# A change to a kernel

A Trainium2 kernel in raw Bass. Each change is traced through the code before it is run; then its result is given, and at the end why.

## The kernel

This version passes the check below. Parts that the changes do not touch are left out, as marked.

~~~python
from contextlib import ExitStack
import numpy as np
import concourse.bass as bass
from concourse import mybir
F32 = mybir.dt.float32
BF16 = mybir.dt.bfloat16
I32 = mybir.dt.int32
U8 = mybir.dt.uint8
ACT = mybir.ActivationFunctionType
ALU = mybir.AluOpType
AXX = mybir.AxisListType.X
B, T, D = 16, 112, 256
S2 = 375
KD = D // 128
G = 4
GT = G * T
NG = B // G
# ... lines 18 to 26 left out
BLOCK = 14
PAIR = 2 * BLOCK
PAIRS = T // PAIR
HALF = BLOCK // 2
FAR = 2 * PAIR
AHEAD = 8
RINGS = 9
UNITS = HEADS * NG
LN_GDN, LN_MOE, LN_ATTN, LN_FFN = 0, 4, 8, 12
SIGNALS = """
const kq_w0 kq_w1 vz_w0 vz_w1 w_gdn w_x0 w_moe w_attn w_x1 w_ffn x_in0 x_in1 x_in2 x_in3 c_ident c_ba c_gdn setup_dve setup_act setup_pool out_done hidden_w0 hidden_w1
# ... lines 38 to 44 stand in the diff
logits route ex gateT_ps gateT bias bias_x expert moe_x
qk q_sb kk_sb v_ps v_sb A_S A_soft A_P A_PT_ps A_PT A_PV attn_x
w12 silu h0 h12 gelu y_ps y ffn_x
"""
def nth(unit, per, n=0):
    return unit * per + n + 1
class Box:
    pass
def p3(ap):
    return ap.rearrange("p (g t) -> p g t", g=G)
# ... lines 55 to 60 left out
def memory(nc, ctx):
# ... lines 62 to 66 left out
    k.before = sb("before", [T, T])
    k.upto = sb("upto", [T, T])
    k.minus_strict = sb("minus_strict", [T, T])
# ... lines 70 to 105 left out
    k.xT = sb("xT", [128, KD, GT])
    k.big_a = sb("big_a", [128, HT, GT])
    k.big_b = sb("big_b", [128, HT, GT])
    k.silu = sb("silu", [128, 2, GT])
    k.small = sb("small", [T, 16, G * EXPERTS])
    k.soft = sb("soft", [T, G, T])
    k.soft_max = sb("soft_max", [T, 4, G])
    k.ps = ctx.enter_context(nc.psum_tensor("ps", [128, 8, 512], F32))
    late = k.hw[1][:, :, :].rearrange("p a b -> p (a b)")
    late1 = k.hw[0][:, :, :].rearrange("p a b -> p (a b)")
    k.gdn_xT = late[:, 0:NG * KD * GT].rearrange("p (g k t) -> p g k t", g=NG, k=KD)
    spare = late[0:T, NG * KD * GT:]
    k.W0, k.W = (spare[:, n * G * DK:(n + 1) * G * DK] for n in range(2))
    k.On = k.xn[:, 0:2, :].rearrange("p a b -> p (a b)")
    k.beta_decay = k.small[:, 0:8, :].rearrange("p a b -> p (a b)").rearrange("p (n h g j) -> p n h g j", n=2, g=NG, j=G)
# ... lines 121 to 126 stand in the diff
    k.oT = k.big_b[:, 4, :]
    k.sz = [k.big_b[:, 5, :], k.big_b[:, 6, :]]
    k.NT = k.big_a[0:T, 4, :]
    k.N2 = k.big_b[0:T, 7, :]
    k.MM = k.big_a[0:T, 6, :]
    k.NI, k.TI = (k.big_a[:, 0, n * BLOCK * BLOCK:(n + 1) * BLOCK * BLOCK] for n in range(2))
    k.tri_tmp = k.big_a[:, 7, :]
    later = k.expert_w[:, :, :].rearrange("p a b -> p (a b)")
    k.DT = [spare[:, 2 * G * DK + n * B * T:2 * G * DK + (n + 1) * B * T].rearrange("p (s t) -> p s t", s=B) for n in range(2)]
# ... lines 136 to 145 stand in the diff
    k.kq_w, k.vz_w = ([w[:, p, :].rearrange("p (n k c) -> p n k c", n=2, k=KD) for p in range(2)] for w in (kq_w, vz_w))
    k.nd = nc.dram_tensor("blocks", (2, B, PAIRS, PAIR, PAIR), F32).ap()
    k.td, k.tn = (nc.dram_tensor(n, (2, 2, B, PAIRS, BLOCK, BLOCK), F32).ap() for n in ("inverses_t", "inverses"))
    k.on_d = nc.dram_tensor("joined", (2, B, PAIRS, BLOCK, BLOCK), F32).ap()
    k.ot_d = nc.dram_tensor("joined_t", (2, 2, B, PAIRS, BLOCK, HALF), F32).ap()
    taken = [0, 0]
    def room(n, where, dt=F32, parts=128):
        words = n if dt == F32 or dt == I32 else (n + 1) // 2
        words += words % 2
# ... lines 155 to 179 left out
    k.gateT = k.big_a[0:EXPERTS, 0, :]
    k.moe_xT = [k.big_a[:, 5:7, :], k.big_a[:, 1:3, :]]
    k.v_attn = k.big_a[0:T, 0:3, :].rearrange("p a b -> p (a b)")[:, 0:G * D].rearrange("p (g d) -> p g d", g=G)
    k.PTs = k.big_a[0:T, 4, :]
# ... lines 184 to 191 left out
        ins = dve.bn_stats(k.stats[:, j, :], k.x[:, first + j, :])
# ... lines 193 to 195 left out
        ins = dve.bn_aggr(k.mean_var[:, j, :], k.stats[:, j, :])
# ... lines 197 to 199 left out
def ln_dve_scale(dve, k, s, n, first):
    dve.wait_ge(s["ln_rstd"], n + 1)
    for j in range(G):
        ins = dve.tensor_scalar(k.xn[:, j, :], k.x[:, first + j, :], k.mean_var[:, j, 0:1], k.rstd[:, j:j + 1],
                                ALU.subtract, ALU.mult)
# ... lines 205 to 214 left out
        ins = pe.transpose(k.ps[:, bank, j * T:(j + 1) * T], k.xn[:, j, c * 128:(c + 1) * 128], k.ident[0:T, 0:T])
    ins.then_inc(s["lnT"], 1)
def ln_copy(eng, k, s, n, c, bank, dst, done):
    eng.wait_ge(s["lnT"], nth(n, KD, c))
    if done == "lnT_act":
        eng.activation(dst, k.ps[:, bank, 0:GT], ACT.Copy).then_inc(s[done], 1)
    else:
        eng.tensor_copy(dst, k.ps[:, bank, 0:GT]).then_inc(s[done], 1)
BATCH = 2 * G
def start_tiles(k):
    flat = k.silu[0:T, :, :].rearrange("p a b -> p (a b)")
    n = 2 * BATCH * HEADS
    gates = [flat[:, i * n:(i + 1) * n].rearrange("p (b s h) -> p b s h", b=2, s=BATCH) for i in range(4)]
    mean_var = flat[:, 4 * n:4 * n + 2 * B].rearrange("p (s c) -> p s c", c=2)
    var = flat[:, 4 * n + 2 * B:4 * n + 3 * B]
    rstd = flat[:, 4 * n + 3 * B:4 * n + 4 * B]
    stats = flat[:, 4 * n + 4 * B:4 * n + 10 * B].rearrange("p (s c) -> p s c", c=6)
    return gates, mean_var, var, rstd, stats
def start_xn(k, g):
# ... lines 234 to 240 stand in the diff
    gates, mean_var, var, rstd, stats = start_tiles(k)
    dve.wait_ge(s[f"x_in{g}"], 16)
    for q in range(G * g, G * g + G):
        ins = dve.bn_stats(stats[:, q, :], k.x[:, q, :])
    ins.then_inc(s["ln"], 1)
    dve.wait_ge(s["ln"], nth(g, 3, 0))
    for q in range(G * g, G * g + G):
        ins = dve.bn_aggr(mean_var[:, q, :], stats[:, q, :])
    ins.then_inc(s["ln"], 1)
# ... lines 250 to 252 left out
def start_dve_scale(dve, k, s, g):
    gates, mean_var, var, rstd, stats = start_tiles(k)
# ... lines 255 to 257 left out
    for j in range(G):
        q = G * g + j
        ins = dve.tensor_scalar(start_xn(k, g)[:, j, :], k.x[:, q, :], mean_var[:, q, 0:1], rstd[:, q:q + 1],
                                ALU.subtract, ALU.mult)
    ins.then_inc(s["xn"], 1)
def start_dve_gate_in(dve, k, s, b):
    (y, t1, t2, bb), _, _, _, _ = start_tiles(k)
    dve.wait_ge(s["ba_t"], 2 * b + 2)
    if b == 0:
        dve.wait_ge(s["c_ba"], 48)
    for g in (2 * b, 2 * b + 1):
        ba = k.ps[0:T, gate_bank(g), GT:GT + G * 16].rearrange("p (g c) -> p g c", g=G)
        at = slice(G * (g % 2), G * (g % 2) + G)
        dve.tensor_tensor(y[:, b, at, :], ba[:, :, HEADS:], k.dt_bias[:, :].unsqueeze(1).to_broadcast([T, G, HEADS]), ALU.add)
        ins = dve.tensor_copy(bb[:, b, at, :], ba[:, :, 0:HEADS])
    ins.then_inc(s["ba_in"], 1)
def start_dve_gate_out(dve, k, s, b):
# ... lines 275 to 278 left out
    dve.tensor_scalar(bb[:, b], bb[:, b], 1.0, None, ALU.add).then_inc(s["gates"], 1)
    dve.wait_ge(s["gates"], nth(b, 4, 0))
    dve.reciprocal(t1[:, b], bb[:, b]).then_inc(s["gates"], 1)
    dve.wait_ge(s["gates"], nth(b, 4, 1))
    dve.tensor_copy(k.gate_rows[:, 0, :, at], t1[:, b].rearrange("p s h -> p h s")).then_inc(s["gates"], 1)
    dve.wait_ge(s["setup_act"], 1)
    dve.scalar_tensor_tensor(k.gate_rows[:, 1, :, at], t2[:, b].rearrange("p s h -> p h s"), -1.0,
                             k.decay[:, :].unsqueeze(2).to_broadcast([T, HEADS, BATCH]), ALU.mult, ALU.mult).then_inc(s["gates"], 1)
def start_pool_root(pool, k, s, g):
    gates, mean_var, var, rstd, stats = start_tiles(k)
    at = slice(G * g, G * g + G)
    pool.wait_ge(s["ln"], nth(g, 3, 2))
    pool.tensor_tensor(rstd[:, at], var[:, at], k.minus_half[:, :], ALU.pow).then_inc(s["ln_rstd"], 1)
# ... lines 292 to 299 stand in the diff
        ins.then_inc(s["lnT"], 1)
# ... lines 301 to 308 stand in the diff
def start_pe_tokens(pe, k, s, g):
    pe.wait_ge(s["ba_sb"], g + 1)
    for j in range(G):
        ins = pe.transpose(k.ps[0:T, gate_bank(g), GT + j * 16:GT + (j + 1) * 16], k.gate_cols[g % 2][:, PER_SEQ[j]], k.ident[0:16, 0:16])
    ins.then_inc(s["ba_t"], 1)
def start_act_copy(act, k, s, g):
    for c, done in enumerate(("lnT_act", "lnT_dve")):
        act.wait_ge(s["lnT"], nth(g, KD, c))
        act.activation(k.gdn_xT[:, g, c, :], k.ps[:, turn_banks(g)[c], 0:GT], ACT.Copy).then_inc(s[done], 1)
def start_act_gates(act, k, s, g):
    act.wait_ge(s["ba"], g + 1)
    if g >= 2:
        act.wait_ge(s["ba_t"], g - 1)
    act.activation(k.gate_cols[g % 2], k.ps[0:16, gate_bank(g), 0:GT], ACT.Copy).then_inc(s["ba_sb"], 1)
# ... lines 323 to 331 left out
PER_SEQ = [slice(j * T, (j + 1) * T) for j in range(G)]
K_, Q_, V_, Z_ = 1, 0, 0, 1
def is_unit(u):
    return 0 <= u < UNITS
def head_due(u, left):
    return (u + left) // NG if is_unit(u + left) and (u + left) % NG == 0 else None
def key_banks(a):
    return ((2, 1), (0, 7))[a % 2 if a < AHEAD else 0]
def key_tiles(k, a):
    n = a % 2 if a < AHEAD else 0
    return k.kT[n], k.qT[n]
def invert_row(dve, k, s, h, t):
    first = (2 * (BLOCK - 1) + 1) * h + 2 * (t - 1)
    if t == 1:
        dve.wait_ge(s["ni_in"], 32 * (h + 1))
        if h:
            dve.wait_ge(s["td_w"], 32 * h)
    if first:
        dve.wait_ge(s["tri"], first)
    NI = k.NI.rearrange("p (m t) -> p t m", m=BLOCK)[:, t, 0:t]
    TI = k.TI.rearrange("p (c m) -> p c m", c=BLOCK)
    tmp = k.tri_tmp[:, 0:t * t].rearrange("p (c m) -> p c m", c=t)
    dve.tensor_tensor(tmp, NI.unsqueeze(1).to_broadcast([128, t, t]), TI[:, 0:t, 0:t], ALU.mult).then_inc(s["tri"], 1)
    dve.wait_ge(s["tri"], first + 1)
    dve.tensor_reduce(TI[:, 0:t, t], tmp, AXX, ALU.add).then_inc(s["tri"], 1)
def rows_first(dve, k, s, h):
    dve.wait_ge(s["tri"], (2 * (BLOCK - 1) + 1) * (h + 1) - 1)
    dve.tensor_copy(k.TIn.rearrange("p (t c) -> p t c", t=BLOCK),
                    k.TI.rearrange("p (c t) -> p t c", c=BLOCK)).then_inc(s["tri"], 1)
def join(eng, k, s, h, part):
    first = 5 * h
    tmp = k.pair_tmp.rearrange("p (t a b) -> p t a b", t=HALF, a=BLOCK)
    def halves(t):
        return t.rearrange("p (t a) -> p t a", t=HALF)
    def product(rows, cols):
        eng.tensor_tensor(tmp, halves(rows).unsqueeze(2).to_broadcast([128, HALF, BLOCK, BLOCK]),
                          cols.rearrange("p (a b) -> p a b", a=BLOCK).unsqueeze(1).to_broadcast([128, HALF, BLOCK, BLOCK]),
                          ALU.mult).then_inc(s["pair"], 1)
    if part == 0:
        eng.wait_ge(s["c_in"], 32 * (h + 1))
        eng.wait_ge(s["pair_in"], 64 * (h + 1))
        if h:
            eng.wait_ge(s["pair"], first)
        product(k.B_half, k.C_full)
    elif part == 1:
        eng.wait_ge(s["pair"], first + 1)
        eng.tensor_reduce(halves(k.Z_half), tmp, AXX, ALU.add).then_inc(s["pair"], 1)
    elif part == 2:
        eng.wait_ge(s["pair"], first + 2)
        product(k.Z_half, k.A_full)
    else:
        eng.wait_ge(s["pair"], first + 3)
        if h:
            eng.wait_ge(s["off_w"], 48 * h)
        eng.tensor_reduce(halves(k.E_half), tmp, AXX, ALU.add).then_inc(s["pair"], 1)
        eng.wait_ge(s["pair"], first + 4)
        eng.tensor_copy(k.Et_half.rearrange("p (s t) -> p s t", s=BLOCK),
                        k.E_half.rearrange("p (t s) -> p s t", t=HALF)).then_inc(s["pair"], 1)
def gdn_pe(pe, k, s):
    ps = k.ps
    def project(w, c_in, bank, done):
        for c in range(KD):
            ins = pe.matmul(ps[:, bank, 0:GT], w[:, c, :], c_in[:, c, :], start=(c == 0), stop=(c == KD - 1))
        ins.then_inc(s[done], 1)
    def keys(a, slot):
        h, g = a // NG, a % NG
        k_bank, q_bank = key_banks(a)
        kT, qT = key_tiles(k, a)
        earlier = a if a >= AHEAD else a - 1
        if slot == 0:
            pe.wait_ge(s[f"kq_w{h % 2}"], 16 * (h // 2 + 1))
            if earlier > 0:
                pe.wait_ge(s["N0"], earlier)
            project(k.kq_w[h % 2][:, K_], k.gdn_xT[:, g], k_bank, "proj_kq")
        elif slot == 2:
            if a == 1:
                pe.wait_ge(s["ba_in"], 1)
            if earlier > 0:
                pe.wait_ge(s["QG"], earlier)
            project(k.kq_w[h % 2][:, Q_], k.gdn_xT[:, g], q_bank, "proj_kq")
        elif slot == 4:
            pe.wait_ge(s["conv_kq"], nth(a, 6, 2))
            for c in PER_SEQ:
                ins = pe.matmul(ps[0:T, k_bank, c], kT[:, c], kT[:, c], start=True, stop=True)
            ins.then_inc(s["kk"], 1)
        elif slot == 3:
            pe.wait_ge(s["cum"], a + 1)
            if a:
                pe.wait_ge(s["gamma"], a)
            else:
                pe.wait_ge(s["ba_in"], 1)
            if a > AHEAD:
                pe.wait_ge(s["On"], a - AHEAD)
            for j, c in enumerate(PER_SEQ):
                ins = pe.matmul(ps[0:T, 6, c], k.soft[:, j, :], k.upto[:, :], start=True, stop=True)
            ins.then_inc(s["logG"], 1)
        elif slot == 10:
            pe.wait_ge(s["conv_kq"], nth(a, 6, 5))
            for c in PER_SEQ:
                ins = pe.matmul(ps[0:T, q_bank, c], kT[:, c], qT[:, c], start=True, stop=True)
            ins.then_inc(s["kq"], 1)
    def values(f, slot):
        h, g = f // NG, f % NG
        if slot == 6:
            pe.wait_ge(s[f"vz_w{h % 2}"], 16 * (h // 2 + 1))
# ... lines 437 to 440 left out
            project(k.vz_w[h % 2][:, V_], k.gdn_xT[:, g], 3, "proj_vz")
        elif slot == 8:
            if f >= 2:
                pe.wait_ge(s["gdn_x"], f - 1)
            project(k.vz_w[h % 2][:, Z_], k.gdn_xT[:, g], 4, "proj_vz")
        elif slot == 13:
            pe.wait_ge(s["conv_v"], nth(f, 3, 2))
            for j, c in enumerate(PER_SEQ):
                ins = pe.transpose(ps[0:T, 3, j * DK:(j + 1) * DK], k.vT[:, c], k.ident[:, :])
            ins.then_inc(s["vtok"], 1)
    def times(lhsT, rhs):
        for j in range(G):
            ins = pe.matmul(ps[0:T, 7, j * DK:(j + 1) * DK], lhsT(j), rhs[:, j * DK:(j + 1) * DK], start=True, stop=True)
        ins.then_inc(s["PW"], 1)
    def solve(u, slot):
        h, g = u // NG, u % NG
        if slot == 0:
            pe.wait_ge(s["N0"], u + 1)
            pe.wait_ge(s[f"dt_in{h % 2}"], 448 * (h // 2 + 1))
            if u:
                pe.wait_ge(s["M2"], u)
            for j, c in enumerate(PER_SEQ):
                ins = pe.matmul(ps[0:T, 5, c], k.Dn[h % 2][:, g * G + j, :], k.N0[u % RINGS][:, c], start=True, stop=True)
            ins.then_inc(s["Mt_ps"], 1)
        elif slot == 2:
            pe.wait_ge(s["Mt"], u + 1)
            if u >= 2:
                pe.wait_ge(s["gdn_x"], u - 1)
            for c in PER_SEQ:
                ins = pe.transpose(ps[0:T, 0, c], k.NT[:, c], k.ident[0:T, 0:T])
            ins.then_inc(s["nat_ps"], 1)
        elif slot == 3:
            pe.wait_ge(s["W0"], u + 1)
            if u:
                pe.wait_ge(s["Wd"], u)
            times(lambda j: k.NT[:, PER_SEQ[j]], k.W0)
        elif slot == 5:
            pe.wait_ge(s["nat"], u + 1)
# ... lines 479 to 481 left out
            ins.then_inc(s["M2_ps"], 1)
        elif slot == 7:
            pe.wait_ge(s["M2"], u + 1)
            pe.wait_ge(s["W"], u + 1)
            times(lambda j: k.N2[:, PER_SEQ[j]], k.W)
        elif slot == 9:
            pe.wait_ge(s["W2"], u + 1)
            times(lambda j: k.DT[h % 2][:, g * G + j, :], k.W)
    def out_of(u):
        pe.wait_ge(s["Wd"], u + 1)
        pe.wait_ge(s["QG"], u + 1)
        pe.wait_ge(s["gamma"], min(u + AHEAD + 1, UNITS))
        if u:
            pe.wait_ge(s["On"], u)
        for j, c in enumerate(PER_SEQ):
            ins = pe.matmul(ps[0:T, 6, j * DK:(j + 1) * DK], k.QG[u % RINGS][:, c], k.W[:, j * DK:(j + 1) * DK],
                            start=True, stop=True)
        ins.then_inc(s["O"], 1)
    def tail(u, slot):
        if slot == 2:
            pe.wait_ge(s["On"], u + 1)
            pe.wait_ge(s["sz"], min(u + 2, UNITS))
            for j in range(G):
                ins = pe.transpose(ps[:, 4, j * T:(j + 1) * T], k.On[:, j * DK:(j + 1) * DK], k.ident[0:T, 0:T])
            ins.then_inc(s["oT"], 1)
        elif slot == 4:
            pe.wait_ge(s["gated"], u + 1)
            pe.wait_ge(s["nat"], min(u + 2, UNITS))
            for j in range(G):
                ins = pe.matmul(ps[0:T, (0, 4)[j // 2], (j % 2) * D:(j % 2 + 1) * D], k.oT[:, j * T:(j + 1) * T],
# ... lines 512 to 532 stand in the diff
            elif a < AHEAD:
                keys(a, slot)
    for slot in range(14):
        values(0, slot)
    for u in range(UNITS):
        for slot in range(14):
            solve(u, slot)
            if is_unit(u + AHEAD):
                keys(u + AHEAD, slot)
            if is_unit(u + 1):
                values(u + 1, slot)
            if is_unit(u - 1):
# ... lines 545 to 547 left out
    for slot in range(4):
        tail(UNITS - 1, slot)
    cross_head_pe(pe, k, s, 0, 1)
    for slot in (4, 5):
        tail(UNITS - 1, slot)
def gdn_act(act, k, s):
    ps = k.ps
    def keys(a, slot):
        h = a // NG
        k_bank, q_bank = key_banks(a)
        kT, qT = key_tiles(k, a)
        if slot == 0:
            act.wait_ge(s["proj_kq"], 2 * a + 1)
            act.activation(kT, ps[:, k_bank, 0:GT], ACT.Copy, scale=k.taps[:, h, 1, TAPS - 1:TAPS]).then_inc(s["tap_kq"], 1)
        elif slot == 2:
            act.wait_ge(s["proj_kq"], 2 * a + 2)
            act.activation(qT, ps[:, q_bank, 0:GT], ACT.Copy, scale=k.taps[:, h, 0, TAPS - 1:TAPS]).then_inc(s["tap_kq"], 1)
        elif slot == 3:
            act.wait_ge(s["logG"], a + 1)
            if a:
                act.wait_ge(s["gam"], 2 * a)
            act.activation(k.gamma, ps[0:T, 6, 0:GT], ACT.Exp).then_inc(s["gamma"], 1)
    def values(f, slot):
        h = f // NG
        if slot == 6:
            act.wait_ge(s["proj_vz"], 2 * f + 1)
            act.activation(k.vT, ps[:, 3, 0:GT], ACT.Copy, scale=k.taps[:, h, 2, TAPS - 1:TAPS]).then_inc(s["tap_v"], 1)
        elif slot == 8:
            act.wait_ge(s["proj_vz"], 2 * f + 2)
            act.activation(k.zT, ps[:, 4, 0:GT], ACT.Tanh, scale=0.5).then_inc(s["tanh"], 1)
        elif slot == 13:
            act.wait_ge(s["vtok"], f + 1)
            if f:
                act.wait_ge(s["W"], f)
            act.activation(k.W0, ps[0:T, 3, 0:G * DK], ACT.Copy).then_inc(s["W0"], 1)
    def solve(u, slot):
        if slot == 2:
            act.wait_ge(s["nat_ps"], u + 1)
            if u:
                act.wait_ge(s["M2_ps"], u)
            act.activation(k.MM, ps[0:T, 0, 0:GT], ACT.Copy).then_inc(s["nat"], 1)
        elif slot == 5:
            act.wait_ge(s["M2_ps"], u + 1)
            if u:
                act.wait_ge(s["PW"], 3 * u - 1)
            act.activation(p3(k.N2)[0:FAR, :, FAR:], ps[0:FAR, 5, 0:G * FAR].rearrange("p (g t) -> p g t", g=G),
                           ACT.Copy).then_inc(s["M2"], 1)
        elif slot == 7:
            act.wait_ge(s["PW"], 3 * u + 2)
            act.activation(k.W, ps[0:T, 7, 0:G * DK], ACT.Copy).then_inc(s["W2"], 1)
        elif slot == 9:
            act.wait_ge(s["PW"], 3 * u + 3)
            act.activation(k.W, ps[0:T, 7, 0:G * DK], ACT.Copy).then_inc(s["Wd"], 1)
    def squares(u):
        act.wait_ge(s["O"], u + 1)
        for j in range(G):
            ins = act.activation(k.On[:, j * DK:(j + 1) * DK], ps[0:T, 6, j * DK:(j + 1) * DK], ACT.Square,
                                 accum_out=k.var_eps[:, j:j + 1])
# ... lines 606 to 624 stand in the diff
    for slot in range(14):
        values(0, slot)
    for u in range(UNITS):
        if u:
            squares(u - 1)
        for slot in range(14):
            solve(u, slot)
            if is_unit(u + AHEAD):
                keys(u + AHEAD, slot)
            if is_unit(u + 1):
                values(u + 1, slot)
    squares(UNITS - 1)
    cross_head_act(act, k, s, 0)
def gdn_dve(dve, k, s):
    ps = k.ps
    def other_taps(h, n, bank, dst, tapped, done, at):
        dve.wait_ge(s[tapped[0]], tapped[1])
        for i in range(1, TAPS):
            dve.scalar_tensor_tensor(p3(dst)[:, :, i:], p3(ps[:, bank, 0:GT])[:, :, 0:T - i],
                                     k.taps[:, h, n, TAPS - 1 - i:TAPS - i], p3(dst)[:, :, i:], ALU.mult, ALU.add).then_inc(s[done], 1)
# ... lines 645 to 651 stand in the diff
            other_taps(h, 1, k_bank, kT, ("tap_kq", 2 * a + 1), "conv_kq", 6 * a)
        elif slot == 3:
            other_taps(h, 0, q_bank, qT, ("tap_kq", 2 * a + 2), "conv_kq", 6 * a + 3)
        elif slot == 4:
            dve.wait_ge(s["kk"], a + 1)
            dve.wait_ge(s["gam"], nth(a, 2, 0))
            if a >= RINGS:
# ... lines 659 to 677 stand in the diff
            other_taps(h, 2, 3, k.vT, ("tap_v", f + 1), "conv_v", 3 * f)
        elif slot == 9:
            dve.wait_ge(s["tanh"], f + 1)
            dve.scalar_tensor_tensor(k.sz[f % 2], k.zT, 1.0, ps[:, 4, 0:GT], ALU.add, ALU.mult).then_inc(s["sz"], 1)
    def solve(u, slot):
        if slot == 0:
            dve.wait_ge(s["Mt_ps"], u + 1)
            if u:
                dve.wait_ge(s["M2_ps"], u)
            dve.tensor_tensor(p3(k.NT), p3(ps[0:T, 5, 0:GT]), k.off_blocks[:, :].unsqueeze(1).to_broadcast([T, G, T]),
                              ALU.mult).then_inc(s["Mt"], 1)
        elif slot == 3:
            dve.wait_ge(s["PW"], 3 * u + 1)
            if u:
                dve.wait_ge(s["O"], u)
            dve.tensor_tensor(k.W, k.W0, ps[0:T, 7, 0:G * DK], ALU.add).then_inc(s["W"], 1)
    def tail(u, slot):
        g = u % NG
        if slot == 1:
            dve.wait_ge(s["squares"], u + 1)
            dve.tensor_scalar(k.var_eps[:, :], k.var_eps[:, :], 1.0 / DK, 1e-6, ALU.mult, ALU.add).then_inc(s["o_var"], 1)
        elif slot == 2:
            dve.wait_ge(s["o_rstd"], u + 1)
            dve.tensor_tensor(four(k.On), four(ps[0:T, 6, 0:G * DK]), k.rstd[:, :].unsqueeze(2).to_broadcast([T, G, DK]),
                              ALU.mult).then_inc(s["On"], 1)
        elif slot == 3:
            dve.wait_ge(s["oT"], u + 1)
            if u == 0:
                dve.wait_ge(s["setup_dve"], 1)
            dve.scalar_tensor_tensor(k.oT, ps[:, 4, 0:GT], k.norm_w[:, 0:1], k.sz[u % 2], ALU.mult, ALU.mult).then_inc(s["gated"], 1)
        elif slot == 5:
# ... lines 709 to 712 left out
            ins.then_inc(s["gdn_x"], 1)
    early, late = {6: (1, 2, 3, 4), 11: (5, 6, 7, 8)}, {1: (9, 10), 6: (11, 12, 13)}
    def rows(h, ts):
        for t in ts:
            invert_row(dve, k, s, h, t)
        if ts and ts[-1] == BLOCK - 1:
            rows_first(dve, k, s, h)
    start_dve_stats(dve, k, s, 0)
    for g in range(1, NG):
# ... lines 722 to 736 stand in the diff
            elif a < AHEAD:
                keys(a, slot)
        if a == 2:
            dve.tensor_scalar(k.norm_w[:, :], k.norm_w[:, :], 0.5, None, ALU.mult).then_inc(s["setup_dve"], 1)
            dve.tensor_copy(p3(k.N2), k.ident[0:T, 0:T].unsqueeze(1).to_broadcast([T, G, T])).then_inc(s["n2_eye"], 1)
        if a == NG + 1:
            rows(0, range(1, BLOCK))
        elif a == NG + 2:
            for part in range(4):
                join(dve, k, s, 0, part)
    for slot in range(14):
        values(0, slot)
    for u in range(UNITS):
        h4, h3, h2 = head_due(u, 4), head_due(u, 3), head_due(u, 2)
        for slot in range(14):
            if is_unit(u - 1):
                tail(u - 1, slot)
            solve(u, slot)
            if is_unit(u + AHEAD):
                keys(u + AHEAD, slot)
            if is_unit(u + 1):
# ... lines 758 to 765 left out
    cross_head_dve(dve, k, s, 0, 1)
    for slot in range(6):
        tail(UNITS - 1, slot)
def gdn_pool(pool, k, s):
    def sums(a):
        h, g = a // NG, a % NG
        if a < NG:
            pool.wait_ge(s["gates"], 4 * (a // 2 + 1))
        if a:
# ... lines 775 to 799 stand in the diff
            sums(u + AHEAD)
        if u:
            root(u - 1)
        if h2 is not None:
            join(pool, k, s, h2, 0)
        if is_unit(u + AHEAD):
# ... lines 806 to 811 stand in the diff
    def diagonal(unit):
        h, g = unit // NG, unit % NG
        if unit % NG == 0 and h >= 2:
            sp.wait_ge(s["ni_in"], 32 * (h - 1))
            sp.wait_ge(s["c_in"], 32 * (h - 1))
        sp.wait_ge(s["N0"], unit + 1)
        for p in range(PAIRS):
            at = slice(p * PAIR, (p + 1) * PAIR)
            sp.dma_start(k.nd[h % 2, g * G:(g + 1) * G, p].rearrange("s j t -> j s t"),
                         p3(k.N0[unit % RINGS])[at, :, at]).then_inc(s[f"nd_w{h % 2}"], 16)
    def half(tile, e):
        return tile[e * B * PAIRS:(e + 1) * B * PAIRS, :]
    def square(tile):
        return tile.rearrange("q (a b) -> q a b", b=BLOCK)
    def pairs(dram):
        return dram.rearrange("s p a b -> (s p) a b")
    FIRST, SECOND = slice(0, BLOCK), slice(BLOCK, PAIR)
    def gather(h):
        sp.wait_ge(s[f"nd_w{h % 2}"], 256 * (h // 2 + 1))
        if h:
            sp.wait_ge(s["tri"], (2 * (BLOCK - 1) + 1) * h)
            sp.wait_ge(s["pair"], 5 * h)
        for e, at in enumerate((FIRST, SECOND)):
            sp.dma_start(square(half(k.NI, e)), pairs(k.nd[h % 2, :, :, at, at])).then_inc(s["ni_in"], 16)
        for e in range(2):
            sp.dma_start(square(half(k.C_full, e)), pairs(k.nd[h % 2, :, :, FIRST, SECOND])).then_inc(s["c_in"], 16)
    def exchange(h):
        sp.wait_ge(s["tri"], (2 * (BLOCK - 1) + 1) * (h + 1))
        if h >= 2:
            sp.wait_ge(s[f"dt_in{h % 2}"], 448 * (h // 2))
        for dram, tile in ((k.td, k.TI), (k.tn, k.TIn)):
            sp.dma_start(dram[h % 2].rearrange("e s p a b -> (e s p) (a b)"), tile).then_inc(s["td_w"], 16)
        sp.wait_ge(s["td_w"], 32 * (h + 1))
        if h:
            sp.wait_ge(s["pair"], 5 * h)
        for e in range(2):
            sp.dma_start(square(half(k.B_half, e)), pairs(k.tn[h % 2, 1, :, :, e * HALF:(e + 1) * HALF])).then_inc(s["pair_in"], 16)
            sp.dma_start(square(half(k.A_full, e)), pairs(k.td[h % 2, 0])).then_inc(s["pair_in"], 16)
        sp.wait_ge(s["zeros"], 4)
        if h >= 2:
            sp.wait_ge(s["PW"], 3 * NG * (h - 1))
        for tile, dram in ((k.Dn, k.tn), (k.DT, k.td)):
            for b in range(T // BLOCK):
                at = slice(b * BLOCK, (b + 1) * BLOCK)
                sp.dma_start(tile[h % 2][at, :, at], dram[h % 2, b % 2, :, b // 2].rearrange("s a b -> a s b")).then_inc(s[f"dt_in{h % 2}"], 16)
    def joined(h):
        sp.wait_ge(s["pair"], 5 * (h + 1))
        for e in range(2):
            sp.dma_start(pairs(k.on_d[h % 2, :, :, e * HALF:(e + 1) * HALF]), square(half(k.E_half, e))).then_inc(s["off_w"], 16)
        sp.dma_start(k.ot_d[h % 2].rearrange("e s p a b -> (e s p) (a b)"), k.Et_half).then_inc(s["off_w"], 16)
    def spread(h):
        sp.wait_ge(s["off_w"], 48 * (h + 1))
        for p in range(PAIRS):
            first, second = (slice(p * PAIR + e * BLOCK, p * PAIR + (e + 1) * BLOCK) for e in range(2))
            sp.dma_start(k.Dn[h % 2][second, :, first], k.on_d[h % 2, :, p].rearrange("s a b -> a s b")).then_inc(s[f"dt_in{h % 2}"], 16)
        for p in range(PAIRS):
            first = slice(p * PAIR, p * PAIR + BLOCK)
            for e in range(2):
                cols = slice(first.stop + e * HALF, first.stop + (e + 1) * HALF)
                sp.dma_start(k.DT[h % 2][first, :, cols], k.ot_d[h % 2, e, :, p].rearrange("s a b -> a s b")).then_inc(s[f"dt_in{h % 2}"], 16)
    def weights(name, h):
        sp.dma_start(k.kq_w[h % 2] if name == "kq" else k.vz_w[h % 2], a[f"{name}_w"][h]).then_inc(s[f"{name}_w{h % 2}"], 16)
    weights("kq", 1)
    weights("vz", 1)
    for u in range(-AHEAD, UNITS):
        unit = u + AHEAD
# ... lines 878 to 880 left out
        if is_unit(unit):
# ... lines 882 to 888 left out
        if is_unit(f) and f % NG == 0 and 1 <= f // NG < HEADS - 1:
# ... lines 890 to 910 left out
def cross_in_sp(sp, k, s, a, l, seq):
    n = l * B + seq
    sp.dma_start(k.ctx[n % 2], a["ctxT"][seq]).then_inc(s[f"ctx{n % 2}"], 16)
    if n >= 2:
        sp.wait_ge(s["mask"], n - 1)
    sp.dma_start(k.mask_raw[l][n % 2], a[f"mask{l}"][seq]).then_inc(s[f"mask_in{n % 2}"], 16)
def cross_sp(sp, k, s, a, l):
    base = l * B
    if l == 0:
# ... lines 920 to 922 left out
        sp.wait_ge(s["O"], UNITS)
# ... lines 924 to 930 left out
    ps, w, n = k.ps, k.xw[l], l * B
# ... lines 932 to 990 left out
def cross_head_dve(dve, k, s, l, part):
    if part == 0 and l == 0:
        dve.wait_ge(s["const"], 64)
        dve.wait_ge(s["w_x0"], 80)
        dve.wait_ge(s["gdn_x"], UNITS - NG + 1)
        cross_norm_dve(dve, k, s, 0, 0, 0)
        dve.wait_ge(s["Mt_ps"], UNITS)
# ... lines 998 to 1003 left out
    elif part == 0:
# ... lines 1005 to 1007 left out
        for m in range(KD):
            for z in range(2):
                at = slice(2 * m + z, 2 * m + z + 1)
                dve.tensor_scalar(k.k_bias[:, at], k.xb_col[:, 1, m:m + 1], k.k_keep[:, z:z + 1], k.k_keep[:, 2 + z:3 + z],
                                  ALU.mult, ALU.add)
# ... lines 1013 to 1018 left out
def cross_norm_dve(dve, k, s, l, seq, part):
# ... lines 1020 to 1028 left out
    else:
# ... lines 1030 to 1032 left out
        dve.tensor_scalar(k.c_xn, k.x[:, seq, :], k.mean_var[:, 0, 0:1], k.c_rstd[:, :], ALU.subtract, ALU.mult).then_inc(s["c_xn"], 1)
# ... lines 1034 to 1037 left out
def cross_pe(pe, k, s, l):
    ps, w, base = k.ps, k.xw[l], l * B
# ... lines 1040 to 1064 left out
    def turned(seq, q):
# ... lines 1066 to 1093 left out
    def keys(seq, m):
        n = base + seq
        if m and seq:
            pe.wait_ge(s["mask_T"], 2 * n + 2)
            if seq >= 2:
                pe.wait_ge(s["onT"], n - 1)
        elif not m:
            pe.wait_ge(s[f"ctx{n % 2}"], 16 * (n // 2 + 1))
            pe.wait_ge(s["qz"], n + 1)
            pe.wait_ge(s["V"], 2 * n + 1)
            if seq >= 2:
                pe.wait_ge(s["on"], n - 1)
            mask_turn(n, (0,), S2)
        for c in range(KD):
            ins = pe.matmul(ps[:, 7, 0:S2], w["k"][:, c, m * 128:(m + 1) * 128], k.ctx[n % 2][:, c, :],
                            start=(c == 0), stop=(c == KD - 1))
        ins.then_inc(s["k_proj"], 1)
# ... lines 1111 to 1145 left out
    def output_turn(seq):
# ... lines 1147 to 1151 left out
        elif is_sequence(seq + 1):
            pe.wait_ge(s["V"], 2 * n + 4)
            if l == 0:
                pe.wait_ge(s["lnT_act"], LN_MOE + 1)
            else:
                pe.wait_ge(s["lnT_dve"], LN_FFN + 1)
# ... lines 1158 to 1162 left out
    def output_back(seq):
        n = base + seq
        pe.wait_ge(s["on"], n + 1)
        if seq == B - 2:
            pe.wait_ge(s["lnT_dve"], (LN_MOE + 1, LN_FFN + KD)[l])
# ... lines 1168 to 1219 left out
    if l == 0:
        pe.wait_ge(s["gdn_x"], UNITS)
    else:
        pe.wait_ge(s["attn_x"], NG)
    for step in range((B + 1) * QUADS + 1):
        seq, q = quad_at(step)
        before, b_q = quad_at(step - 1)
# ... lines 1227 to 1245 left out
        elif l and (seq, q) == (B, 1):
            pe.wait_ge(s["w_ffn"], 64)
            pe.wait_ge(s["lnT_dve"], LN_FFN + KD)
        if l and step in range(B * QUADS + 1, B * QUADS + 1 + BEGUN_FFN):
            ffn_pe_gate(pe, k, s, 0, step - B * QUADS - 1)
def cross_act(act, k, s, l):
    ps, base = k.ps, l * B
# ... lines 1253 to 1299 left out
    for step in range((B + 1) * QUADS + 1):
        seq, q = quad_at(step)
        before, b_q = quad_at(step - 1)
# ... lines 1303 to 1307 left out
        elif q == 2:
            if is_sequence(seq - 1):
# ... lines 1310 to 1312 left out
                act.activation(k.oa, ps[:, 6, 0:GT], ACT.Copy).then_inc(s["oa"], 1)
# ... lines 1314 to 1335 left out
def cross_dve(dve, k, s, l):
    ps, base = k.ps, l * B
    def maximum(seq, q, r):
        n = base + seq
        Q = 4 * n + q
        if q == 0 and r == 0:
            dve.wait_ge(s["mask"], n + 1)
# ... lines 1343 to 1365 left out
    def mask_rows(seq):
        n = base + seq
        dve.wait_ge(s["mask"], n + 1)
# ... lines 1369 to 1373 left out
    def normalize(seq):
# ... lines 1375 to 1381 left out
        dve.tensor_tensor(heads_of(k.on), o_ps[:, :, 0:XD], k.inv.unsqueeze(2).to_broadcast([T, XH, XD]),
                          ALU.mult).then_inc(s["on"], 1)
# ... lines 1384 to 1391 left out
        before, b_q = quad_at(step - 1)
# ... lines 1393 to 1447 left out
def cross_pool(pool, k, s, l):
    base = l * B
    def weights(seq, q, r):
# ... lines 1451 to 1456 left out
        pool.tensor_tensor(P.bitcast(I32), P.bitcast(I32), k.mask_I[n % 2], ALU.mult).then_inc(s["weights"], 1)
    def mask(seq):
# ... lines 1459 to 1462 left out
        pool.tensor_scalar(k.mask_add[n % 2], k.mask_raw[l][n % 2], 0.0, NEG, ALU.is_equal, ALU.mult).then_inc(s["mask"], 1)
# ... lines 1464 to 1470 left out
        before, b_q = quad_at(step - 1)
# ... lines 1472 to 1489 left out
def gating_pe(pe, k, s, g, piece):
    ps, xT = k.ps, k.moe_xT[g % 2]
    if piece == 3:
        ln_pe(pe, k, s, LN_MOE + g, 6)
    elif piece == 4:
        pe.wait_ge(s["lnT_act"], LN_MOE + g + 1)
        pe.wait_ge(s["lnT_dve"], LN_MOE + g + 1)
# ... lines 1497 to 1517 left out
    ps, j, e, bank = k.ps, n // 4, 2 * (n % 4), n % 4
# ... lines 1519 to 1521 left out
        ins = pe.matmul(ps[0:T, bank, :], k.moe_xT[g % 2][:, c, j * T:(j + 1) * T], k.expert_w[:, c, e * D:(e + 2) * D],
                        start=(c == 0), stop=(c == KD - 1))
# ... lines 1524 to 1535 left out
def gating_act(act, k, s, g, piece):
# ... lines 1537 to 1544 left out
    elif piece == 11:
# ... lines 1546 to 1548 left out
        act.activation(k.gateT, k.ps[0:EXPERTS, 5, 0:GT], ACT.Copy).then_inc(s["gateT"], 1)
# ... lines 1550 to 1555 left out
    ps = k.ps
# ... lines 1557 to 1605 left out
def expert_dve(dve, k, s, g, n):
    ps, j, e, bank = k.ps, n // 4, 2 * (n % 4), n % 4
# ... lines 1608 to 1610 left out
    for q in range(2):
        if 32 * g + 2 * n + q:
            dve.wait_ge(s["moe_x"], 32 * g + 2 * n + q)
        dve.scalar_tensor_tensor(xs, ps[0:T, bank, q * D:(q + 1) * D], small_tile(k, GATES[g % 2])[:, j, e + q:e + q + 1], xs,
                                 ALU.mult, ALU.add).then_inc(s["moe_x"], 1)
# ... lines 1616 to 1631 left out
def attention_pe(pe, k, s):
    ps, qk = k.ps, k.big_b
    def project_qk(g):
        pe.wait_ge(s["lnT_act"], LN_ATTN + g + 1)
        pe.wait_ge(s["lnT_dve"], LN_ATTN + g + 1)
# ... lines 1637 to 1683 left out
def attention_act(act, k, s):
    ps, qk = k.ps, k.big_b
    def queries(g):
        for n in range(KD):
            act.wait_ge(s["qk"], nth(g, 4, n))
            act.activation(qk[:, n, :], ps[:, QK_BANKS[n], 0:GT], ACT.Copy, scale=1.0 / 16).then_inc(s["q_sb"], 1)
# ... lines 1690 to 1698 left out
    for g in range(NG):
# ... lines 1700 to 1707 left out
        act.activation(k.PTs, ps[0:T, 1, 0:GT], ACT.Copy).then_inc(s["A_PT"], 1)
# ... lines 1709 to 1711 left out
def attention_dve(dve, k, s):
    ps, qk = k.ps, k.big_b
    mx, tot = k.soft_max[:, 0, :], k.soft_max[:, 1, :]
    def keys(g):
        for n in range(KD, 2 * KD):
            dve.wait_ge(s["qk"], nth(g, 4, n))
            dve.tensor_copy(qk[:, n, :], ps[:, QK_BANKS[n], 0:GT]).then_inc(s["kk_sb"], 1)
# ... lines 1719 to 1721 left out
    for g in range(NG):
# ... lines 1723 to 1728 left out
        dve.tensor_tensor(k.soft[:, :, :], p3(ps[0:T, 0, 0:GT]),
                          k.causal_neg[:, :].unsqueeze(1).to_broadcast([T, G, T]), ALU.add).then_inc(s["A_soft"], 1)
# ... lines 1731 to 1777 left out
def ffn_act_gate(act, k, s, g, m):
# ... lines 1779 to 1781 left out
    act.activation(k.silu[:, m % 2, :], k.ps[:, 2 + m % 2, 0:GT], ACT.Silu, scale=k.hid_s[:, 0, m:m + 1]).then_inc(s["silu"], 1)
def ffn_dve_gate(dve, k, s, g, m):
    dve.wait_ge(s["silu"], nth(g, HT, m))
    dve.wait_ge(s["w12"], nth(g, 2 * HT, 2 * m + 1))
    dve.scalar_tensor_tensor(k.big_a[:, m, :], k.ps[:, 4 + m % 2, 0:GT], k.hid_s[:, 1, m:m + 1], k.silu[:, m % 2, :],
                             ALU.mult, ALU.mult).then_inc(s["h0"], 1)
def ffn_pe(pe, k, s):
    ps = k.ps
    layers = ((k.big_a, k.big_b), (k.big_b, k.big_a))
    for g in range(NG):
        if g:
            pe.wait_ge(s["lnT_dve"], LN_FFN + KD * g + KD)
# ... lines 1794 to 1820 left out
def ffn_act(act, k, s):
    ps = k.ps
    layers = ((k.big_a, k.big_b), (k.big_b, k.big_a))
    for g in range(NG):
        for m in range(0 if g else 2, HT):
            ffn_act_gate(act, k, s, g, m)
        for n, (_, dst) in enumerate(layers):
            for m in range(HT):
                act.wait_ge(s["h12"], nth(g, 2 * HT, n * HT + m))
                act.activation(dst[:, m, :], ps[:, m % 4, 0:GT], ACT.Gelu, scale=k.hid_s[:, 2 + n, m:m + 1]).then_inc(s["gelu"], 1)
def ffn_dve(dve, k, s):
    ps = k.ps
# ... lines 1833 to 1837 left out
    for g in range(NG):
# ... lines 1839 to 1844 left out
        for n in range(2):
            dve.wait_ge(s["y_ps"], 2 * g + n + 1)
            dve.tensor_tensor(y[:, 2 * n:2 * n + 2, :], two(ps[0:T, 4 + n, :]),
                              k.w3_s[:, :].unsqueeze(1).to_broadcast([T, 2, D]), ALU.mult).then_inc(s["y"], 1)
# ... lines 1849 to 1854 left out
def sync_program(sp, k, s, a, out):
# ... lines 1856 to 1870 left out
    sp.dma_start(k.vz_w[0], a["vz_w"][0]).then_inc(s["vz_w0"], 16)
# ... lines 1872 to 1999 left out
~~~

## The check

Each version is built for the chip and then run in the instruction-level simulator with its race detector on. The run must end, and the outputs must be finite and agree with the reference within bounds. A version can fail by a data race, a semaphore race, a deadlock, NaN or inf, wrong values, a read of memory that it has not written, or a refusal by the build. The simulator fills memory that was never written with NaN and refuses most reads of bytes that still belong to an earlier tile.

## Change 1, to the kernel above

~~~diff
--- before.py
+++ after.py
@@ -38,7 +38,7 @@
 ln ln_rstd xn lnT lnT_act lnT_dve
 ba ba_sb ba_t ba_in soft_plus gates
 zeros proj_kq tap_kq conv_kq proj_vz tap_v conv_v cum kk tanh sz logG gamma gam kq N0 QG vtok W0
-nd_w0 nd_w1 ni_in c_in tri n2_eye td_w pair_in pair off_w dt_in0 dt_in1 nat_ps nat Mt_ps Mt M2_ps M2 PW W W2 Wd O squares o_var o_rstd On oT gated out gdn_x
+nd_w0 nd_w1 ni_in c_in tri n2_eye td_w pair_in pair off_w dt_in0 dt_in1 faded nat_ps nat Mt_ps Mt M2_ps M2 PW W W2 Wd O squares o_var o_rstd On oT gated out gdn_x
 ctx0 ctx1 mask_in0 mask_in1 vx_ones k_bias
 c_ln c_rstd c_xn k_proj k_sb xnT xT q_proj qz v_proj V mask mask_max mask01 mask_T_ps mask_T S max max_T qx ST
 exp weights0 weights PV oa c_oT inv on x_bias onT_ps onT o_proj c_x
@@ -121,6 +121,7 @@
     k.gate_rows = k.small[:, 0:8, :].rearrange("p a b -> p (a b)").rearrange("p (n h s) -> p n h s", n=2, h=HEADS)
     k.gate_cols = [k.big_b[0:16, n, :] for n in (3, 5)]
     k.gamma = k.big_a[0:T, 1, :]
+    k.fade_i = p3(k.big_a[0:T, 5, :])
     k.gam_s, k.gam_i = p3(k.big_a[0:T, 2, :]), p3(k.big_a[0:T, 3, :])
     k.qT, k.kT = ([k.big_b[:, n, :] for n in pair] for pair in ((0, 6), (1, 4)))
     k.vT, k.zT = (k.big_b[:, n, :] for n in (2, 3))
@@ -136,10 +137,11 @@
     k.Dn = [later[0:T, n * B * T:(n + 1) * B * T].rearrange("p (s t) -> p s t", s=B) for n in range(2)]
     at, pieces = 0, []
     for n in (HALF * BLOCK, BLOCK * BLOCK, BLOCK * BLOCK, HALF * BLOCK, HALF * BLOCK, HALF * BLOCK, BLOCK * BLOCK,
-              HALF * BLOCK * BLOCK, 4 * KD * 128):
+              HALF * BLOCK * BLOCK, 4 * KD * 128, GT):
         pieces.append(k.w12[:, :, :, :].rearrange("p a b c -> p (a b c)")[:, at:at + n])
         at += n
-    k.B_half, k.A_full, k.C_full, k.Z_half, k.E_half, k.Et_half, k.TIn, k.pair_tmp, vz_w = pieces
+    k.B_half, k.A_full, k.C_full, k.Z_half, k.E_half, k.Et_half, k.TIn, k.pair_tmp, vz_w, fade = pieces
+    k.fade_s = p3(fade[0:T, :])
     k.N0 = [late1[0:T, n * GT:(n + 1) * GT] for n in range(RINGS)]
     k.QG = [late1[0:T, (RINGS + n) * GT:(RINGS + n + 1) * GT] for n in range(RINGS)]
     vz_w = vz_w.rearrange("p (n c) -> p n c", n=2)
@@ -234,7 +236,7 @@
     other = k.big_a[0:T, 2:5, :].rearrange("p a b -> p (a b)")[:, 0:G * D]
     return other.rearrange("p (g d) -> p g d", g=G) if g % 2 else k.xn
 def turn_banks(g):
-    return ((3, 4), (5, 0))[g % 2]
+    return (5, 0) if g == 1 else (3, 4)
 def gate_bank(g):
     return (6, 7, 3, 4)[g]
 def start_dve_stats(dve, k, s, g):
@@ -292,8 +294,8 @@
 def start_pe_turn(pe, k, s, g):
     pe.wait_ge(s["xn"], g + 1)
     if g >= 2:
-        pe.wait_ge(s["lnT_act"], g - 1)
-        pe.wait_ge(s["lnT_dve"], g - 1)
+        pe.wait_ge(s["lnT_act"], (1, 3)[g - 2])
+        pe.wait_ge(s["lnT_dve"], (1, 3)[g - 2])
     for c in range(KD):
         for j in range(G):
             ins = pe.transpose(k.ps[:, turn_banks(g)[c], j * T:(j + 1) * T], start_xn(k, g)[:, j, c * 128:(c + 1) * 128], k.ident[0:T, 0:T])
@@ -301,8 +303,9 @@
 def start_pe_gates(pe, k, s, g):
     if g == 0:
         pe.wait_ge(s["c_ba"], 48)
-    pe.wait_ge(s["lnT_act"], g + 1)
-    pe.wait_ge(s["lnT_dve"], g + 1)
+    turned = g + 1 if g < 2 else NG
+    pe.wait_ge(s["lnT_act"], turned)
+    pe.wait_ge(s["lnT_dve"], turned)
     for c in range(KD):
         ins = pe.matmul(k.ps[0:16, gate_bank(g), 0:GT], k.ba_w[:, c, :], k.gdn_xT[:, g, c, :], start=(c == 0), stop=(c == KD - 1))
     ins.then_inc(s["ba"], 1)
@@ -512,21 +515,33 @@
                                 k.gdn_out_w[:, u // NG, :], start=True, stop=True)
             ins.then_inc(s["out"], 1)
     pe.wait_ge(s["c_ident"], 16)
-    for g in (0, 1):
-        start_pe_turn(pe, k, s, g)
-        start_pe_gates(pe, k, s, g)
+    start_pe_turn(pe, k, s, 0)
+    start_pe_gates(pe, k, s, 0)
+    start_pe_turn(pe, k, s, 1)
     keys(0, 0)
+    start_pe_turn(pe, k, s, 2)
+    start_pe_gates(pe, k, s, 1)
+    keys(0, 2)
     start_pe_tokens(pe, k, s, 0)
     start_pe_tokens(pe, k, s, 1)
-    keys(0, 2)
-    for g in (2, 3):
-        start_pe_turn(pe, k, s, g)
-        start_pe_gates(pe, k, s, g)
+    start_pe_turn(pe, k, s, 3)
+    keys(1, 0)
+    keys(0, 4)
+    start_pe_gates(pe, k, s, 2)
     pe.wait_ge(s["c_gdn"], 112)
     keys(0, 3)
+    keys(1, 2)
+    start_pe_gates(pe, k, s, 3)
     start_pe_tokens(pe, k, s, 2)
     start_pe_tokens(pe, k, s, 3)
-    for a in range(1, AHEAD + 1):
+    keys(1, 3)
+    keys(0, 10)
+    keys(1, 4)
+    keys(2, 0)
+    keys(1, 10)
+    keys(2, 2)
+    keys(2, 3)
+    for a in range(3, AHEAD + 1):
         for slot in (4, 0, 3, 10, 2):
             if slot in (4, 10):
                 keys(a - 1, slot)
@@ -606,19 +621,27 @@
         ins.then_inc(s["squares"], 1)
     act.wait_ge(s["c_ba"], 48)
     act.activation(k.decay[:, :], k.decay[:, :], ACT.Exp).then_inc(s["setup_act"], 1)
-    for g in (0, 1):
-        start_act_copy(act, k, s, g)
-        start_act_gates(act, k, s, g)
+    start_act_copy(act, k, s, 0)
+    start_act_gates(act, k, s, 0)
+    start_act_copy(act, k, s, 1)
     act.wait_ge(s["c_gdn"], 112)
     keys(0, 0)
+    start_act_copy(act, k, s, 2)
+    start_act_gates(act, k, s, 1)
+    keys(0, 2)
     start_act_soft_plus(act, k, s, 0)
-    keys(0, 2)
-    for g in (2, 3):
-        start_act_copy(act, k, s, g)
-        start_act_gates(act, k, s, g)
+    keys(1, 0)
+    start_act_copy(act, k, s, 3)
+    start_act_gates(act, k, s, 2)
     keys(0, 3)
+    keys(1, 2)
+    start_act_gates(act, k, s, 3)
+    keys(1, 3)
+    keys(2, 0)
     start_act_soft_plus(act, k, s, 1)
-    for a in range(1, AHEAD):
+    keys(2, 2)
+    keys(2, 3)
+    for a in range(3, AHEAD):
         for slot in (0, 3, 2):
             keys(a, slot)
     act.wait_ge(s["n2_eye"], 1)
@@ -645,7 +668,7 @@
             if i < TAPS - 1:
                 dve.wait_ge(s[done], at + i)
     def keys(a, slot):
-        h, g = a // NG, a % NG
+        h = a // NG
         k_bank, q_bank = key_banks(a)
         kT, qT = key_tiles(k, a)
         if slot == 2:
@@ -659,19 +682,13 @@
                 dve.wait_ge(s["Mt_ps"], a - RINGS + 1)
                 old = (a - RINGS) // NG
                 dve.wait_ge(s[f"nd_w{old % 2}"], 256 * (old // 2 + 1))
-            for j, c in enumerate(PER_SEQ):
-                ins = dve.scalar_tensor_tensor(k.N0[a % RINGS][:, c], ps[0:T, k_bank, c], k.beta_decay[:, 0, h, g, j:j + 1],
-                                               k.gam_s[:, j, :], ALU.mult, ALU.mult)
-            ins.then_inc(s["N0"], 1)
+            dve.tensor_tensor(p3(k.N0[a % RINGS]), p3(ps[0:T, k_bank, 0:GT]), k.gam_s, ALU.mult).then_inc(s["N0"], 1)
         elif slot == 10:
             dve.wait_ge(s["kq"], a + 1)
             dve.wait_ge(s["gam"], nth(a, 2, 1))
             if a >= RINGS:
                 dve.wait_ge(s["O"], a - RINGS + 1)
-            for j, c in enumerate(PER_SEQ):
-                ins = dve.scalar_tensor_tensor(k.QG[a % RINGS][:, c], ps[0:T, q_bank, c], k.beta_decay[:, 0, h, g, j:j + 1],
-                                               k.gam_i[:, j, :], ALU.mult, ALU.mult)
-            ins.then_inc(s["QG"], 1)
+            dve.tensor_tensor(p3(k.QG[a % RINGS]), p3(ps[0:T, q_bank, 0:GT]), k.gam_i, ALU.mult).then_inc(s["QG"], 1)
     def values(f, slot):
         h = f // NG
         if slot == 7:
@@ -722,15 +739,16 @@
         start_dve_stats(dve, k, s, g)
         start_dve_scale(dve, k, s, g - 1)
     start_dve_scale(dve, k, s, NG - 1)
-    start_dve_gate_in(dve, k, s, 0)
     dve.wait_ge(s["c_gdn"], 112)
     keys(0, 2)
+    start_dve_gate_in(dve, k, s, 0)
+    keys(0, 3)
     start_dve_gate_out(dve, k, s, 0)
-    keys(0, 3)
-    start_dve_gate_in(dve, k, s, 1)
     for a in range(1, AHEAD + 1):
         for slot in (2, 4, 3, 10):
-            if a == 1 and slot == 10:
+            if a == 2 and slot == 2:
+                start_dve_gate_in(dve, k, s, 1)
+            elif a == 2 and slot == 4:
                 start_dve_gate_out(dve, k, s, 1)
             if slot in (4, 10):
                 keys(a - 1, slot)
@@ -775,25 +793,37 @@
             pool.wait_ge(s["logG"], a)
         pool.tensor_tensor(k.soft[:, :, :], k.before[:, :].unsqueeze(1).to_broadcast([T, G, T]),
                            k.beta_decay[:, 1, h, g, :].unsqueeze(2).to_broadcast([T, G, T]), ALU.mult).then_inc(s["cum"], 1)
+    def fades(a):
+        h, g = a // NG, a % NG
+        if a < NG:
+            pool.wait_ge(s["gates"], 4 * (a // 2 + 1))
+        if a:
+            pool.wait_ge(s["gam"], 2 * a)
+        beta = k.beta_decay[:, 0, h, g, :].unsqueeze(2).to_broadcast([T, G, T])
+        for tile, mask in ((k.fade_s, k.minus_strict), (k.fade_i, k.upto)):
+            pool.tensor_tensor(tile, mask[:, :].unsqueeze(1).to_broadcast([T, G, T]), beta, ALU.mult).then_inc(s["faded"], 1)
     def gammas(a):
         pool.wait_ge(s["gamma"], a + 1)
+        pool.wait_ge(s["faded"], 2 * a + 2)
         if a:
             pool.wait_ge(s["N0"], a)
             pool.wait_ge(s["QG"], a)
-        pool.tensor_tensor(k.gam_s, p3(k.gamma), k.minus_strict[:, :].unsqueeze(1).to_broadcast([T, G, T]), ALU.mult).then_inc(s["gam"], 1)
-        pool.tensor_tensor(k.gam_i, p3(k.gamma), k.upto[:, :].unsqueeze(1).to_broadcast([T, G, T]), ALU.mult).then_inc(s["gam"], 1)
+        pool.tensor_tensor(k.gam_s, p3(k.gamma), k.fade_s, ALU.mult).then_inc(s["gam"], 1)
+        pool.tensor_tensor(k.gam_i, p3(k.gamma), k.fade_i, ALU.mult).then_inc(s["gam"], 1)
     def root(u):
         pool.wait_ge(s["o_var"], u + 1)
         pool.tensor_tensor(k.rstd[:, :], k.var_eps[:, :], k.minus_half[:, :], ALU.pow).then_inc(s["o_rstd"], 1)
     for g in range(NG):
         start_pool_root(pool, k, s, g)
-    for tile in (k.DT[0], k.DT[1], k.Dn[0], k.Dn[1]):
-        pool.memset(tile, 0.0).then_inc(s["zeros"], 1)
     pool.wait_ge(s["c_gdn"], 112)
     sums(0)
+    fades(0)
     for a in range(AHEAD):
         sums(a + 1)
         gammas(a)
+        fades(a + 1)
+        if a < 4:
+            pool.memset((k.DT[0], k.DT[1], k.Dn[0], k.Dn[1])[a], 0.0).then_inc(s["zeros"], 1)
     for u in range(UNITS):
         h2 = head_due(u, 2)
         if u and is_unit(u + AHEAD):
@@ -806,6 +836,8 @@
             gammas(u + AHEAD)
         if h2 is not None:
             join(pool, k, s, h2, 2)
+        if is_unit(u + AHEAD + 1):
+            fades(u + AHEAD + 1)
     cross_norm_pool(pool, k, s, 0, 0)
     root(UNITS - 1)
 def gdn_sp(sp, k, s, a):
~~~

### Trace

1. The diff, hunk by hunk.
   - SIGNALS gains `faded`.
   - `fade_i` is `big_a[0:T, 5, :]`. `fade_s` is a new 448-word piece at the end of the `w12` carve.
   - `turn_banks`: only g=1 uses (5, 0); g=0, 2, 3 use (3, 4). Turn waits become `(1, 3)[g - 2]`. Gates 2 and 3 wait for all four copies.
   - PE start order: turns, gates, tokens and keys 0 to 2 are interleaved by hand, and the loop starts at 3.
   - ACT start order: the same kind of interleave.
   - DVE: N0 and QG become one `tensor_tensor` each, without beta. The gate steps move.
   - Pool: `fades` is added, `gammas` multiplies by the fade tiles, and the `zeros` memsets move into the startup loop.

2. New storage. The old pieces take 98+196+196+98+98+98+196+1372+1024 = 3376 words, and 448 more make 3824. Does `w12` hold that? Its declaration is left out. The `hw[1]` carve uses 3584+1024+3584 = 8192 words if DK is 128, which fits HT=8 with a hidden size of 1024; two gate matrices would then be 2·2·1024 = 4096 words. Nothing printed contradicts the fit. `fade_i` in row 5 must miss the odd `start_xn`, which is rows 2 to 4 cut to 1024 words, ending at word 128 of row 4. It also misses NI/TI (row 0), gamma (1), gam (2, 3), NT (4), MM (6) and tri_tmp (7). `moe_xT` takes row 5 only in the later MoE phase. The load of `w12` is left out, but the neighbouring `vz_w` pieces are read by PE until `values(31)`, at u=30, while the last fade read is `gammas(31)` at u=23.

3. Values. Old N0 was kk·beta·(gamma·minus_strict); the new one is kk·(gamma·(minus_strict·beta)). Beta was a `[T,1]` scalar per j; now it is `beta_decay[:, 0, h, g, :].unsqueeze(2)` broadcast to [T, G, T], so the same partition and the same j. QG uses `upto` in the same way. The product is the same apart from rounding. On DVE only the kk or kq operand is in PSUM, and the output is SBUF, which the Trainium skill's PSUM page allows. Pool reads and writes only SBUF.

4. Pool ordering. `fades(0)` waits gates 4 and c_gdn, then gives faded 2. `gammas(0)` waits faded 2 and gives gam 2. `fades(1)` waits gam 2 before overwriting the tiles. Middle: startup a=7 runs `fades(8)`, making faded 18, and u=0 runs `gammas(8)`, which waits 18. Last: u=22 runs `fades(31)`, making 64, and u=23 runs `gammas(31)`, which waits 64. Consecutive Pool instructions need semaphores according to the Trainium skill's GPSIMD page only for cross-core reads; here waits exist in both directions anyway. Both fade tiles are written before their first read.

5. PSUM banks on the start path.
   - Turn 0 uses 3, 4 and turn 1 uses 5, 0. Turn 2 into 3, 4 waits `lnT_act` and `lnT_dve` 1, so copy 0 has read them. Turn 3 waits 3, so copy 2 is done.
   - Gates 2 (bank 3) and gates 3 (bank 4) wait 4, so copy 3 has finished with both banks. The old per-g count would have been too small here; `turned` closes it.
   - `keys(1, 0)` writes bank 0 with no N0 wait (`earlier` is 0). The preceding gates 1 waited 2 on both counters, so copy 1 is complete.
   - `keys(1, 2)` writes bank 7, where gate 1 and its tokens sit; `pe.wait_ge(s["ba_in"], 1)` covers the DVE read, and tokens 1 waited `ba_sb` 2 for the ACT read.
   - `keys(0, 3)` writes bank 6 after `ba_in` 1. `keys(1, 3)` waits gamma 1.
   - `keys(2, 0)` in bank 2 waits N0 1; `keys(2, 2)` in bank 1 waits QG 1. `keys(0, 4)`, `keys(0, 10)`, `keys(1, 4)`, `keys(1, 10)` wait conv_kq 3, 6, 9, 12.

6. Counter order. PE raises proj_kq in the order (0,0), (0,2), (1,0), (1,2), (2,0), (2,2): values 1 to 6. ACT serves them in that order, so tap_kq matches 2a+1 and 2a+2. DVE runs (0,2), (0,3), (1,2), (1,3), (2,2), (2,3), giving conv_kq 3, 6, 9, 12, 15, 18. logG and gamma come in unit order on PE and ACT. lnT stays in g order.

7. Is there a cycle at the first gate batch? ACT copies 0 and 1, `keys(0,0)`, copy 2 and gates 1 meet PE in that order. DVE `keys(0,2)` needs tap 1, already given. PE tokens 0, 1 give ba_t 2, so DVE `gate_in(0)` gives ba_in 1, which the ACT softplus can use. DVE `keys(0,3)` needs tap 2, given before the softplus. `gate_out(0)` then gives gates 4, Pool `sums(0)` gives cum 1, and PE `keys(0,3)` can run. Before that, PE passes turn 3, `keys(1,0)`, `keys(0,4)` (conv 3) and gates 2 (copy 3, which ACT issues after `keys(1,0)`). ACT gates 2 precedes its `keys(0,3)`, and PE gates 2 precedes PE `keys(0,3)`. No cycle.

8. And at the second batch? Pool `sums(2)` stands before `gammas(1)` and waits gates 8. DVE reaches `gate_out(1)` after `keys(1,2)`, `keys(0,4)`, `keys(1,3)`, `keys(0,10)`, `gate_in(1)`, `keys(2,2)`. These need gam 2 at most, from `gammas(0)`. `gate_in(1)` needs ba_t 4: PE tokens 2, 3 need ba_sb 4 from ACT gates 3, which comes before ACT `keys(1,3)`. `keys(2,2)` needs tap 5; PE `keys(2,0)` needs N0 1, given. ACT softplus 1 follows `keys(2,0)`, and `gate_in(1)` precedes DVE `keys(2,2)`. So gates 8 arrives, `gammas(1)` runs, and DVE `keys(1,4)` (gam 3), placed after `gate_out(1)`, proceeds. PE `keys(2,3)` needs cum 3 and gamma 2; both exist. The loop at 3 enters with N0 2 and QG 2 reachable.

9. SBUF reuse at start. Does `gammas(0)` overwrite rows 2 and 3 while turn 3 still reads the odd xn? Its gamma 1 comes from ACT `keys(0,3)`, issued after copy 3 (lnT 8) and after logG 1, which PE raises after turn 3. Ordered. ACT gates 2 overwrites `gate_cols[0]` after ba_t 1. `gate_out(1)` writes sequences 8 to 15 of `gate_rows`, while Pool reads units 0 and 1, which are sequences 0 to 7: disjoint.

10. Moved memsets. `zeros` reaches 4 at a=3, after `fades(4)`, which needs gam 8. SP `exchange` waits zeros 4 before filling Dn and DT. DVE can get through a=4 to reach `rows(0)` at a=5 without exchange, so no cycle. DT starts after gdn_xT, W0 and W, so the later memset touches none of them.

11. Left-out lines include the `w12` declaration and load, the scale waits and the softplus waits; nothing printed makes them fail. The riskiest new access is gates 2 and 3 landing in banks 3 and 4 just used by turn 3, closed by `turned = g + 1 if g < 2 else NG`. The next is overwriting the fade tiles, closed by `pool.wait_ge(s["gam"], 2 * a)`. The forecast is a pass, with the remaining risk in unseen users of the new storage.

Verdict before the run: it passes the check (chance of passing: 86 in 100).

### Result

The version passed the check. It also gave the right result on a Trainium2 chip.

## Why change 1 passed

A near version failed with a data race:

~~~text
PsumBankConflict: PSUM bank conflict (core 0): Activation READ(ps) and the earlier PE WRITE(ps) both use PSUM bank 3, partitions 0-31, and nothing orders them: the earlier instruction is PE instruction #56 and engine Activation is only synchronized with PE instructions through #50.
Prior Instruction I-921 :  PE Matmult out=[dt.float32@ps_set+1536:[[4096, 16], [1, 448]]] in=[dt.float32@h2_w_set+2240:[[8192, 128], [1, 448]], dt.float32@ba_w_set+16:[[32, 128], [1, 16]]] start_tensor_calc=False stop_tensor_calc=True tile_size=(128, 32) tile_position=(0, 0)  update:S[s_ba]++1
[cut]
~~~

From that version to this one:

~~~diff
--- before.py
+++ after.py
@@ -304,6 +304,7 @@
     if g == 0:
         pe.wait_ge(s["c_ba"], 48)
-    pe.wait_ge(s["lnT_act"], g + 1)
-    pe.wait_ge(s["lnT_dve"], g + 1)
+    turned = g + 1 if g < 2 else NG
+    pe.wait_ge(s["lnT_act"], turned)
+    pe.wait_ge(s["lnT_dve"], turned)
     for c in range(KD):
         ins = pe.matmul(k.ps[0:16, gate_bank(g), 0:GT], k.ba_w[:, c, :], k.gdn_xT[:, g, c, :], start=(c == 0), stop=(c == KD - 1))
~~~

The place most easily broken is `start_pe_gates` for g=2. The new `turn_banks` sends turn 3 to banks (3, 4), and `gate_bank(2)` is 3. PE issues turn 3 before gates 2. `start_act_copy(act, k, s, 3)` must read bank 3 before the gate matmul overwrites it. `turned = g + 1 if g < 2 else NG` makes gates 2 wait for 4 on `lnT_act` and `lnT_dve`, so copy 3 has finished.

The near version waited `g + 1`, that is 3, which proves only copy 2. Its message names that matmul: output offset 1536 = 3·512 is bank 3, 16 partitions; input offset 2240 = (2·2+1)·448 is `gdn_xT` for g=2, c=1; it increments `s_ba`. The Activation reader is likely copy 3, c=0; the message does not name its instruction. Neither `keys(1, 0)` nor `keys(0, 4)` between turn 3 and gates 2 waits for copy 3.

Before the change, turn 3 used (5, 0), so 3 sufficed for gates 2.

The deciding rule, from the message and the Trainium skill's PSUM page: two engines on one bank and quadrant must be ordered.

The trace in hindsight. Step 5 decided it: "Gates 2 (bank 3) and gates 3 (bank 4) wait 4, so copy 3 has finished with both banks."

Step 5 is false in one half of "The old per-g count would have been too small here": for gates 3, `g + 1` is already 4, equal to NG. Only gates 2, at 3, fell short, as the near version's message shows.

Step 2 rested on left-out lines for the size and load of `w12`, and guessed DK and the hidden size; the pass settles that the build found room and that no fault showed there. The softplus and scale waits that step 11 names as left out raised no fault in the run.

To carry over. When a change reassigns PSUM banks or reorders work on them, recompute, for each later writer of a moved bank, which reader's count its wait must now reach; a per-index count that fitted the old banks may stop one reader short.
